# A change to a kernel

A Trainium2 kernel in Tile for eight cores. Each change is traced through the code before it is run; then its result is given, and at the end why.

## The inputs

From the reference program:

~~~python
kernel_name = 'mk_sandwich_d1_jaxref_r8_70da3d'
~~~

The reference program's inputs, by name, type and shape, before any split over the cores:

~~~text
L0_attn_x: bfloat16 [4, 512, 256]
L0_attn_Wqkv: bfloat16 [256, 768]
L0_attn_Wlr: bfloat16 [256, 12]
L0_attn_Wm: bfloat16 [256, 4]
L0_attn_bm: bfloat16 [4]
L0_attn_Ws: bfloat16 [256, 4]
L0_attn_bs: bfloat16 [4]
L0_attn_Wo: bfloat16 [256, 256]
L0_attn_w0: bfloat16 [4, 64, 64]
L0_attn_w1: bfloat16 [4, 64, 64]
L0_attn_w2: bfloat16 [4, 64, 64]
L0_attn_o_norm_g: bfloat16 [64]
L0_attn_qk_scale: bfloat16 [256, 2]
L0_attn_qk_offset: bfloat16 [256, 2]
L0_ffn_proj1: bfloat16 [1024, 256]
L0_ffn_proj1_bias: bfloat16 [1024]
L0_ffn_proj2: bfloat16 [256, 1024]
L0_ffn_proj2_bias: bfloat16 [256]
L0_ffn_gate_w: bfloat16 [256, 8]
~~~

## The kernel

This version passes the check below. Parts that the changes do not touch are left out, as marked.

~~~python
import math
import ml_dtypes
import numpy as np
import concourse.bass as bass
from concourse import mybir
F32, F16, BF16 = mybir.dt.float32, mybir.dt.float16, mybir.dt.bfloat16
ALU = mybir.AluOpType
ACT = mybir.ActivationFunctionType
AX = mybir.AxisListType
ET = mybir.EngineType
NS = [
    (4.0848, -6.8946, 2.927),
    (3.9505, -6.3029, 2.6377),
    (3.7418, -5.5913, 2.3037),
    (2.8769, -3.1427, 1.2046),
    (2.8366, -3.0525, 1.2012),
]
LR_INV = float(0.01 + np.log(-np.expm1(-0.01)))
GROUPS = [list(range(8))]
ORDER = (1, 2, 0)
SLOT = {1: 0, 2: 1, 0: 2}
US = (slice(0, 64), slice(64, 128))
def input_shard_spec():
    h = "hbm"
    return {
        "L0_attn_x": (("core_a", "core_b"), None, None),
        "L0_attn_Wlr": (None, h),
# ... lines 28 to 33 left out
        "L0_attn_w2": (h, None, None),
        "L0_attn_qk_scale": (h, None),
        "L0_attn_qk_offset": (h, None),
    }
class Filler:
    def __init__(self, active=30):
        self.now = 0.0
        self.queue = []
        self.active = active
        self.room = dict(a=0.0, d=0.0, p=0.0, g=0.0, c=0.0)
    def add(self, *gens):
        for g in gens:
            self.queue.append([g, self.now, None])
            self._peek(self.queue[-1])
    def push(self, g):
        self.add(g)
        return len(self.queue) - 1
    def _peek(self, e):
        e[2] = next(e[0], None)
        if e[2] is None:
            self.queue.remove(e)
            return False
        return True
    def _step(self, e):
        eng, cost = e[2][:2]
        extra = e[2][2] if len(e[2]) > 2 else 0
        e[1] = max(self.now, e[1]) + (cost + extra) / 1000 + (0.5 if eng == "p" else 0.4)
        self._peek(e)
    def slot(self, dt, a=0.45, d=0.42, p=0.4, g=0.9, c=1.0):
        for k, r in dict(a=a, d=d, p=p, g=g, c=c).items():
            self.room[k] = min(self.room[k] + r * dt * 1000, 300.0) if r else min(self.room[k], 0.0)
        for e in list(self.queue[: self.active]):
            while e in self.queue:
                if e[2][0] == "wait":
                    if not e[2][1]() or not self._peek(e):
                        break
                    continue
                eng, cost = e[2][:2]
                if e[1] > self.now or self.room[eng] <= 0:
                    break
                self.room[eng] -= cost
                self._step(e)
        self.now += dt
    def _try(self, e):
        while e in self.queue:
            if e[2][0] != "wait":
                self._step(e)
                return True
            if not e[2][1]():
                return False
            if not self._peek(e):
                return True
        return False
    def finish(self, *gens):
        idle = 0
        want = [e for g in gens for e in self.queue if e[0] is g]
        while any(e in self.queue for e in want):
            moved = False
            for e in want:
                if e in self.queue:
                    moved |= self._try(e)
            if not moved and not any([self._try(e) for e in list(self.queue)]):
                idle += 1
                assert idle < 20, "background work is stuck"
            else:
                idle = 0
            self.now += 0.2
def kernel(tc, ins, outs):
    nc = tc.nc
    pe, dve, act, pool, sp = nc.tensor, nc.vector, nc.scalar, nc.gpsimd, nc.sync
    I = {k[3:]: v[tuple(slice(None) for _ in v.shape)] for k, v in ins.items()}
    out = outs[0]
    eye = np.eye(128)
    est = np.concatenate([np.eye(64), np.eye(64)], 0)
    qi = np.arange(128)[:, None]
    kj = np.arange(128)[None, :]
# ... lines 110 to 116 left out
    cen = np.full((128, 2), -1.0 / 256)
    cb_np = np.concatenate([eye, e0_np, am, sel, cen], 1).astype(ml_dtypes.bfloat16)
    ch_np = np.concatenate([eye, est] + [(b / c) * est for a, b, c in NS[1:]], 1).astype(np.float16)
    cf_np = np.concatenate([a * est for a, b, c in NS] + [np.ones((128, 64))], 1).astype(np.float32)
    cb_d = nc.inline_tensor(cb_np, name="const_b")
    ch_d = nc.inline_tensor(ch_np, name="const_h")
    cf_d = nc.inline_tensor(cf_np, name="const_f")
    def mm(o, l, r, start=True, stop=True):
        return pe.matmul(o, l, r, start=start, stop=stop)
    def mm2(o, l, r, start=True, stop=True):
        for s in US:
            mm(o[s, :], l[s, :], r[s, :], start=start, stop=stop)
    with (
        tc.sbuf_pool(name="pers", bufs=1) as P1,
        tc.sbuf_pool(name="work", bufs=3) as WK,
        tc.psum_pool(name="ps", bufs=4) as PS,
        tc.manual_schedule(engines={ET.PE, ET.DVE, ET.Activation, ET.Pool, ET.SP}),
    ):
        F = Filler()
        slot = F.slot
        xb = P1.tile([128, 4, 256], BF16, name="xb")
        wq = P1.tile([128, 2, 394], BF16, name="wq")
        ch = P1.tile([128, 448], F16, name="ch")
        cb = P1.tile([128, 578], BF16, name="cb")
        cf = P1.tile([128, 384], F32, name="cf")
        wst = P1.tile([128, 3, 64], BF16, name="wst")
        wo = P1.tile([128, 2, 256], BF16, name="wo")
        qks = P1.tile([128, 4], BF16, name="qks")
        gbc = P1.tile([128, 64], BF16, name="gbc")
        bms = P1.tile([128, 4], BF16, name="bms")
        p1T = P1.tile([128, 2, 1024], BF16, name="p1T")
        p2r = P1.tile([128, 8, 256], BF16, name="p2r")
        p2n = P1.tile([128, 2, 1024], BF16, name="p2n")
        bias = P1.tile([128, 1280], BF16, name="bias")
        halfs = P1.tile([128, 8], F32, name="halfs")
        onesc = P1.tile([128, 1], F16, name="onesc")
        bias10 = P1.tile([128, 10], F32, name="bias10")
# ... lines 154 to 176 left out
        sp.dma_start(out=wo[:], in_=I["attn_Wo"].rearrange("(k p) f -> p k f", p=128))
        ident_h, est_h = ch[:, 0:128], ch[:, 128:192]
        bI = lambda i: ch[:, 192 + (i - 1) * 64 : 192 + i * 64]
        ident_b, e0 = cb[:, 0:128], cb[:, 128:256]
        amask = cb[:, 256:512]
        selb = cb[:, 512:576]
        negc = cb[:, 576:577]
        aI = lambda i: cf[:, i * 64 : (i + 1) * 64]
        ones_f = cf[:, 320:384]
        b1r, b2r = bias[:, 0:1024], bias[:, 1024:1280]
        WTs, W1bs = [], []
        for v in range(4):
            t0 = P1.tile([128, 128], BF16, name=f"wT0_{v}")
            t2 = P1.tile([128, 128], BF16, name=f"wT2_{v}")
            t1 = P1.tile([128, 128], BF16, name=f"w1b_{v}")
# ... lines 192 to 208 left out
        cbank = [PS.tile([128, 512], F32, name=f"cb{j}", tag=f"c{j}", bufs=1) for j in range(3)]
        spare = PS.tile([128, 512], F32, name="spare", tag="c3", bufs=1)
        banks = [0.0] * 4
        def chain_ps(j):
            return cbank[j][:, 0:64]
        def bank(shape, dt, name):
            return PS.tile(shape, dt, name=name, tag="m")
        def free():
            banks.append(F.now + 0.6)
        def reserve(force=False):
            if banks and (force or banks[0] <= F.now):
                banks.pop(0)
                return True
            return False
        bank_free = ("wait", reserve)
        def W(shape, dt, name):
            return WK.tile(shape, dt, name=name)
        def bc2(ap):
            return ap.rearrange("p (u d) -> p u d", u=2)
        def small_pow(dst, src, e, n, p=128):
            o = 0 if e > 0 else 4
            pool.tensor_tensor(dst, src, halfs[0:p, o : o + n], ALU.pow)
        xnT = P1.tile([128, 2, 512], F16, name="xnT")
        vraw = P1.tile([128, 4, 128], F16, name="vraw")
        smt = P1.tile([128, 4, 10], F32, name="smt")
        zkv = [P1.tile([128, 256], F16, name=f"zkv{c}") for c in range(4)]
        zT = [P1.tile([128, 2, 128], F16, name=f"zT{c}") for c in range(3)]
        qT = [P1.tile([128, 128], F16, name=f"qT{c}") for c in range(4)]
        hfk = [P1.tile([128, 2], F32, name=f"hfk{c}") for c in range(3)]
        psi = [P1.tile([128, 2], F32, name=f"psi{c}") for c in range(3)]
        lr = P1.tile([128, 4, 6], F32, name="lr")
        mmb = P1.tile([128, 4], F32, name="mmb")
        scl = P1.tile([128, 4, 2], F32, name="scl")
        kls = [[P1.tile([128, 128], F16, name=f"kl{c}_{j}") for j in range(3)] for c in range(3)]
        done = set()
        wait = lambda key: ("wait", lambda: key in done)
        mv0 = P1.tile([128, 2], F32, name="mv0")
        hr0 = P1.tile([128, 1], F32, name="hr0")
        r0 = P1.tile([128, 1], F32, name="r0")
        def project(c):
# ... lines 249 to 255 left out
            ve = W([128, 1], F32, "p_ve")
            dve.tensor_scalar(ve[:], mv[:, 1:2], 1e-5, None, ALU.add)
            yield "g", 505
            rs = W([128, 1], F32, "p_rs")
            small_pow(rs[:], ve[:], -0.5, 1)
            yield "d", 256
            xn = W([128, 256], F16, "p_xn")
            dve.tensor_scalar(xn[:], xb[:, c, :], mv[:, 0:1], rs[:], ALU.subtract, ALU.mult)
            yield bank_free
            yield "p", 214
            tp = bank([128, 2, 128], F16, "xtp")
            for k in range(2):
                pe.transpose(tp[:, k, :], xn[:, k * 128 : (k + 1) * 128], ident_h)
            yield "a", 264
            act.activation(xnT[:, :, c * 128 : (c + 1) * 128], tp[:], ACT.Copy)
            free()
            yield bank_free
            pq = bank([128, 266], F32, "pq")
            for k in range(2):
                yield "p", 222
                xc = xnT[:, k, c * 128 : (c + 1) * 128]
                mm(pq[:], xc, wq[:, k, 128:394], start=(k == 0), stop=(k == 1))
# ... lines 278 to 280 left out
            if c == 3:
# ... lines 282 to 284 left out
                done.add(("xnT", c))
                return
            yield "a", 264
            th = W([128, 256], F16, "p_th")
# ... lines 289 to 297 left out
            for u in range(2):
                yield "a", 240
                junk = W([128, 64], F32, "junk")
                act.activation(junk[:], z[:, US[u]], ACT.Square, scale=2.0, accum_out=ss[:, u : u + 1])
            yield "g", 664
            t2 = W([128, 2], F32, "p_t2")
            small_pow(t2[:], ss[:], 0.5, 2)
            yield "d", 70
            dve.tensor_scalar(t2[:], t2[:], 4e-5, None, ALU.add)
            yield "d", 80
            dve.reciprocal(hfk[c][:], t2[:])
            yield "d", 70
            dve.tensor_tensor(psi[c][:], hfk[c][:], hfk[c][:], ALU.mult)
            yield bank_free
            yield "p", 214
            tp = bank([128, 2, 128], F16, "ztp")
            for k in range(2):
                pe.transpose(tp[:, k, :], z[:, k * 128 : (k + 1) * 128], ident_h)
            yield "a", 264
            act.activation(zT[c][:], tp[:], ACT.Copy)
            free()
            done.add(("z", c))
        def first_rows():
            yield "d", 256
            xn = W([128, 256], F16, "p_xn")
            dve.tensor_scalar(xn[:], xb[:, 0, :], mv0[:, 0:1], r0[:], ALU.subtract, ALU.mult)
            yield bank_free
            yield "p", 214
            tp = bank([128, 2, 128], F16, "xtp")
            for k in range(2):
                pe.transpose(tp[:, k, :], xn[:, k * 128 : (k + 1) * 128], ident_h)
            yield "a", 264
            act.activation(xnT[:, :, 0:128], tp[:], ACT.Copy)
            free()
            yield bank_free
            yield "p", 214
            pv = bank([128, 128], F32, "pv0")
            for k in range(2):
                mm(pv[:], xnT[:, k, 0:128], wq[:, k, 256:384], start=(k == 0), stop=(k == 1))
            yield "a", 158
# ... lines 338 to 340 left out
        def queries(c0):
            for c in (c0, c0 + 1):
                yield wait(("xnT", c))
            yield bank_free
            pq = bank([128, 256], F32, "pqq")
            for i in range(2):
                yield "p", 214
# ... lines 348 to 370 left out
            yield "d", 270
            qn = W([128, 256], F16, "q_n")
            dve.tensor_tensor(
                qn[:].rearrange("p (g d) -> p g d", g=4),
                z[:].rearrange("p (g d) -> p g d", g=4),
                f[:].unsqueeze(2).to_broadcast([128, 4, 64]),
                ALU.mult,
            )
            yield bank_free
            yield "p", 214
            tp = bank([128, 2, 128], F16, "qqtp")
            for i in range(2):
                pe.transpose(tp[:, i, :], qn[:, i * 128 : (i + 1) * 128], ident_h)
            for i in range(2):
                yield "a", 158
                act.activation(qT[c0 + i][:], tp[:, i, :], ACT.Copy)
                done.add(("q", c0 + i))
            free()
        def rates(c0, c1):
            for c in range(c0, c1):
                yield wait(("smt", c))
            n = c1 - c0
            T = lambda nm: W([128, n, 6], F32, f"{nm}{n}")
            zl = smt[:, c0:c1, 0:6]
            yield "d", 75
            az = T("r_az")
            dve.scalar_tensor_tensor(az[:], zl, -1.0, zl, ALU.mult, ALU.max)
            yield "a", 100
            ex = T("r_ex")
            act.activation(ex[:], az[:], ACT.Exp, scale=-1.0)
            yield "d", 150
            den = T("r_den")
            dve.tensor_scalar(den[:], ex[:], 4.0, 6.0, ALU.mult, ALU.add)
            num = T("r_num")
            dve.scalar_tensor_tensor(num[:], ex[:], 6.0, ex[:], ALU.add, ALU.mult)
            yield "d", 160
            rd = T("r_rd")
            dve.reciprocal(rd[:], den[:])
            w = T("r_w")
            dve.tensor_scalar(w[:], ex[:], 1.0, None, ALU.add)
            yield "d", 75
            y = T("r_y")
            dve.tensor_tensor(y[:], num[:], rd[:], ALU.mult)
            yield "a", 100
            E = T("r_E")
            act.activation(E[:], y[:], ACT.Exp)
            yield "d", 150
            sm = T("r_sm")
            dve.tensor_tensor(sm[:], w[:], E[:], ALU.add)
            df = T("r_df")
            dve.tensor_tensor(df[:], w[:], E[:], ALU.subtract)
            yield "d", 180
            rs = T("r_rs")
            dve.reciprocal(rs[:], sm[:])
            yz = T("r_yz")
            dve.scalar_tensor_tensor(yz[:], zl, 0.0, y[:], ALU.max, ALU.add)
            yield "d", 75
            dq = T("r_dq")
            dve.tensor_tensor(dq[:], df[:], rs[:], ALU.mult)
            yield "d", 75
            dve.scalar_tensor_tensor(lr[:, c0:c1, :], dq[:], 2.0, yz[:], ALU.mult, ALU.add)
            for c in range(c0, c1):
                done.add(("lr", c))
        def weighted(c, e="d"):
            yield wait(("lr", c))
            yield wait(("z", c))
            eng = dve if e == "d" else pool
            lw = W([128, 6], F32, "lw")
            yield "d", 75
            dve.tensor_tensor(
                lw[:].rearrange("p (u i) -> p u i", u=2),
                lr[:, c, :].rearrange("p (u i) -> p u i", u=2),
                psi[c][:].unsqueeze(2).to_broadcast([128, 2, 3]),
                ALU.mult,
            )
            for j, src in ((1, 128), (2, 0), (0, 0)):
                yield e, 160 if e == "d" else 330
                eng.tensor_tensor(
                    bc2(kls[c][j][:]),
                    bc2(zkv[c][:, src : src + 128]),
                    lw[:, j::3].unsqueeze(2).to_broadcast([128, 2, 64]),
                    ALU.mult,
                )
            done.add(("kl", c))
        def gates(c):
            yield wait(("smt", c))
            yield "d", 75
            gl = W([128, 4], F32, "gl")
# ... lines 459 to 479 left out
        nrm = P1.tile([128, 3], F32, name="nrm")
        Wm = {j: wst[:, j, :] for j in range(3)}
        W1g = [P1.tile([128, 2, 128], BF16, name=f"w1g{v}") for v in range(4)]
        def place_T(v, j, wn):
            ta, tb = chain_ps(j), (cbank[1] if j == 0 else spare)[:, 0:64]
            mm(ta[US[0], :], wn[US[0], :], est_h[US[0], :])
            mm(tb[US[1], :], wn[US[1], :], est_h[US[1], :])
            dve.tensor_copy(WTs[v][j][0:64, 0:64], ta[0:64, :])
            act.activation(WTs[v][j][64:128, 64:128], tb[64:128, :], ACT.Copy)
        def init_norms():
            sqs = P1.tile([128, 3], F32, name="sqs")
            for j in range(3):
                yield "a", 240
                junk = W([128, 64], F32, "junk")
                act.activation(junk[:], wst[:, j, :], ACT.Square, accum_out=sqs[:, SLOT[j] : SLOT[j] + 1])
            yield "g", 823
            small_pow(nrm[:], sqs[:], -0.5, 3)
            done.add("nrm")
        Gp, GTp = {}, {}
        def update(c, last=(), early=(), kl0=()):
# ... lines 500 to 534 left out
            S = {}
            gs = {}
            for j in ORDER:
# ... lines 538 to 540 left out
                zb = P1.tile([128, 64], BF16, name=f"zb{j}_{v}")
# ... lines 542 to 546 left out
                act.activation(junk[:], zb[:], ACT.Square, accum_out=ssp[:, SLOT[j] : SLOT[j] + 1])
                S[j] = dict(Z=zb)
                GTp[j] = zb
            for j in ORDER:
                pA = chain_ps(j)
                mm2(pA, S[j]["Z"], S[j]["Z"])
# ... lines 553 to 562 left out
            dve.tensor_scalar(ssb[:], ss[:], 1e-14, 1.0 / b, ALU.add, ALU.mult)
            for j in ORDER:
                gs[j] = chain_ps(j)
                for s in US:
                    mm(gs[j][s, :], left[j][:, s], right[j][:, s])
            pBs = {}
            for j in ORDER:
                G = P1.tile([128, 64], F32, name=f"G{j}_{v}")
                if c == 0:
                    dve.tensor_copy(G[:], gs[j])
                else:
                    dve.scalar_tensor_tensor(G[:], Gp[j][:], mmb[:, c : c + 1], gs[j], ALU.mult, ALU.add)
                Gp[j] = G
                pBs[j] = chain_ps(j)
                mm2(pBs[j], S[j]["A"], S[j]["A"])
            for _ in range(4):
                F.slot(0.3, a=0.8, d=0.7, p=0.8, g=0, c=0)
            wb = W([128, 3], F32, "nwb")
            dve.scalar_tensor_tensor(wb[:], t1[:], 2e-7 / b, ssb[:], ALU.mult, ALU.add)
# ... lines 582 to 586 left out
            dve.reciprocal(s_[:], u[:])
            sl = lambda j: slice(SLOT[j], SLOT[j] + 1)
            for j in ORDER:
                S[j]["tmp"] = W([128, 64], F32, f"tm{j}")
                dve.scalar_tensor_tensor(S[j]["tmp"][:], S[j]["A"][:], bs2[:, sl(j)], aI(0), ALU.mult, ALU.add)
# ... lines 592 to 595 left out
                act.activation(S[j]["X"][:], Gp[j][:], ACT.Copy, scale=s_[:, sl(j)])
            for j in ORDER:
                S[j]["P"] = W([128, 64], F16, f"P{j}")
                dve.scalar_tensor_tensor(
                    S[j]["P"][:], pBs[j], cs4[:, sl(j)], S[j]["tmp"][:], ALU.mult, ALU.add
                )
            F.slot(0.3, a=0.3, d=0.3, p=0.6)
            F.slot(0.3, a=0.3, d=0.3, p=0.6)
            ssw = W([128, 3], F32, "ssw")
            wu = {}
            for i in range(5):
                a, b, cc_ = NS[i]
                gap = lambda: slot(0.2, g=0.9 if i < 4 else 0, c=1.0 if i < 3 else 0)
                if i == 3:
                    F.finish(*early)
                if i:
                    for j in ORDER:
                        Z = S[j]["Z"]
                        pA = chain_ps(j)
                        mm2(pA, Z, Z)
                        A = W([128, 64], F16, f"A{j}1")
                        act.activation(A[:], pA, ACT.Copy)
                        S[j]["A"] = A
                        gap()
                    for j in ORDER:
                        A = S[j]["A"]
                        pB = chain_ps(j)
                        Pm = W([128, 64], F16, f"P{j}")
                        mm2(pB, A, A, stop=False)
                        mm2(pB, A, bI(i), start=False)
                        dve.scalar_tensor_tensor(Pm[:], pB, cc_, aI(i), ALU.mult, ALU.add)
                        S[j]["P"] = Pm
                        gap()
                for j in ORDER:
                    Pm, X = S[j]["P"], S[j]["X"]
                    if i < 4:
# ... lines 632 to 634 left out
                        ZX = W([128, 2, 64], F16, f"ZX{j}")
                        if j == 0:
                            dve.tensor_copy(ZX[:], pZX)
                        else:
                            act.activation(ZX[:], pZX, ACT.Copy)
                        Z2, X2 = ZX[:, 0, :], ZX[:, 1, :]
                        S[j]["Z"], S[j]["X"] = Z2, X2
                        gap()
                    else:
                        pX = chain_ps(j)
                        mm2(pX, Pm, X)
# ... lines 646 to 648 left out
                        if j == 0:
# ... lines 650 to 652 left out
                            )
                        else:
                            act.activation(junk[:], wu[j][:], ACT.Square, accum_out=ssw[:, SLOT[j] : SLOT[j] + 1])
            t3 = W([128, 3], F32, "wt3")
            small_pow(t3[:], ssw[:], 0.5, 3)
            for _ in range(4):
                F.slot(0.25, a=0.9, d=0.8, p=0.9, g=0, c=0)
            u3 = W([128, 3], F32, "wu3")
            dve.scalar_tensor_tensor(u3[:], t3[:], 1e-5, nrm[:], ALU.add, ALU.mult)
            r3 = W([128, 3], F32, "wr3")
            dve.reciprocal(r3[:], u3[:])
            for gname in last:
                F.finish(gname)
            F.slot(0.3, a=0.6, d=0.5, p=0.6, g=0, c=0)
            v1 = c + 1
            wn = {}
            for j in (0, 2):
                wn[j] = W([128, 64], BF16, f"wn{j}")
                dve.tensor_scalar(wn[j][:], wu[j][:], r3[:, sl(j)], None, ALU.mult)
            for s in US:
                pool.tensor_scalar(W1bs[v1][s, s], wu[1][s, :], r3[s, sl(1)], 0.0, ALU.mult, ALU.add)
            for j in (0, 2):
                place_T(c + 1, j, wn[j])
            done.add(("W", c + 1))
            if c < 2:
                F.slot(0.3, a=0.6, d=0.3, p=0.6, g=0, c=0)
                F.slot(0.3, a=0.6, d=0.3, p=0.6, g=0, c=0)
            if c < 2:
                for j in range(3):
                    m = P1.tile([128, 64], F32, name=f"wm{j}_{c}")
                    Wm[j] = m[:]
                def masters(ms=dict(Wm)):
                    for j in range(3):
                        yield "g", 180
                        pool.tensor_scalar(ms[j], wu[j][:], r3[:, sl(j)], 0.0, ALU.mult, ALU.add)
                return masters()
        att = [None] * 4
        qsc = P1.tile([128, 4], F32, name="qsc")
        aqT = P1.tile([128, 2, 512], F16, name="aqT")
        def attn_proj(c0):
            for c in (c0, c0 + 1):
                yield wait(("xnT", c))
            if c0 == 0:
                yield "d", 70
# ... lines 697 to 700 left out
            for k in range(2):
                yield bank_free
                pa = bank([128, 256], F32, "pa")
                for kb in range(2):
                    yield "p", 213
# ... lines 706 to 715 left out
        def attention(c):
            yield wait(("aq", max(c - 1, 0)))
            yield wait(("aq", c))
            w0 = 128 if c == 0 else 0
            yield bank_free
            yield "p", 213
            pS = bank([128, 256], F32, "pS")
            mm(pS[:, w0:256], aqT[:, 0, c * 128 : (c + 1) * 128],
               aqT[:, 1, c * 128 - 128 + w0 : (c + 1) * 128], start=True, stop=False)
            yield "p", 213
            mm(pS[:, w0:256], ident_b, amask[:, w0:256], start=False, stop=True)
            yield "d", 330
            mx = W([128, 1], F32, "amx")
            dve.tensor_reduce(mx[:], pS[:, w0:256], AX.X, ALU.max, negate=True)
            yield "a", 450
            pr = W([128, 256], F16, "apr")
            rsum = W([128, 1], F32, "ars")
            act.activation(pr[:, w0:256], pS[:, w0:256], ACT.Exp, bias=mx[:], accum_out=rsum[:])
            free()
            yield "d", 70
            ri = W([128, 1], F32, "ari")
            dve.reciprocal(ri[:], rsum[:])
            yield bank_free
            yield "p", 214
            tp = bank([128, 2, 128], F16, "atp")
            ks = [1] if c == 0 else [0, 1]
            for k in ks:
                pe.transpose(tp[:, k, :], pr[:, k * 128 : (k + 1) * 128], ident_h)
            yield "a", 264
            prT = W([128, 2, 128], F16, "aprT")
            act.activation(prT[:, ks[0] : 2, :], tp[:, ks[0] : 2, :], ACT.Copy)
            free()
            yield bank_free
            yield "p", 214
            pv = bank([128, 128], F32, "apv")
            for k in ks:
                mm(pv[:], prT[:, k, :], vraw[:, c - 1 + k, :], start=(k == ks[0]), stop=(k == 1))
            yield "a", 250
            at = P1.tile([128, 128], F32, name=f"att{c}")
            act.activation(at[:], pv[:], ACT.Copy, scale=ri[:])
            free()
            att[c] = at
            done.add(("att", c))
        rv = [P1.tile([128, 128], BF16, name=f"rv{c}") for c in range(4)]
        def ttt_out(c):
            v = c
            yield wait(("q", c))
            yield wait(("W", c))
            yield bank_free
            yield "p", 107
            tp = bank([128, 128], BF16, "w1tp")
            pe.transpose(tp[:], W1bs[v][:], ident_b)
            yield "a", 158
            act.activation(W1g[v][:, 0, :], tp[:], ACT.Copy)
            yield "d", 135
            dve.tensor_tensor(
                bc2(W1g[v][:, 1, :]), bc2(tp[:]), gbc[:].unsqueeze(1).to_broadcast([128, 2, 64]), ALU.mult
            )
            free()
            yield bank_free
            yield "p", 214
            pg = bank([128, 256], F32, "pog")
            mm(pg[:, 0:128], WTs[v][0][:], qT[c][:])
            mm(pg[:, 128:256], WTs[v][2][:], qT[c][:])
# ... lines 780 to 790 left out
            yield "p", 213
            po = bank([128, 256], F32, "po")
            mm(po[:], gh[:], W1g[v][:].rearrange("p a b -> p (a b)"))
            ss = W([128, 2], F32, "oss")
            for u in range(2):
                yield "a", 200
                junk = W([128, 64], F32, "junk")
                act.activation(junk[:], po[:, US[u]], ACT.Square, accum_out=ss[:, u : u + 1])
            yield "d", 70
            dve.tensor_scalar(ss[:], ss[:], 1.0 / 64, 1e-5, ALU.mult, ALU.add)
            yield "g", 664
            r = W([128, 2], F32, "or")
            small_pow(r[:], ss[:], -0.5, 2)
            yield wait(("gates", c))
            yield wait(("att", c))
            yield "d", 70
            dve.tensor_tensor(r[:], r[:], scl[:, c, :], ALU.mult)
            yield "d", 270
            o = W([128, 128], BF16, "o")
            for u in range(2):
                dve.scalar_tensor_tensor(
                    o[:, US[u]], po[:, 128 + u * 64 : 192 + u * 64], r[:, u : u + 1], att[c][:, US[u]],
                    ALU.mult, ALU.add,
                )
            free()
            yield "c", 1500, 700
            with tc.collective(replica_groups=GROUPS, shared_outs=[rv[c][:]], sems=1) as cc:
                inc = cc.remote_dma_broadcast_einops(
                    rv[c][:], o[:], remote_sem=cc.sems[0], rearrange="R (S i) d -> S (R i) d"
                )
                cc.wait_inc(cc.sems[0], inc, acquire=[rv[c][:]])
            done.add(("rv", c))
        p2T = P1.tile([128, 8, 256], F16, name="p2T")
        woc = P1.tile([128, 2, 256], F16, name="woc")
        b2c = P1.tile([128, 256], F16, name="b2c")
        def ffn_weights():
# ... lines 827 to 843 left out
            yield bank_free
            pm = bank([128, 8], F32, "pm")
            for b in range(8):
                if b % 2 == 0:
# ... lines 848 to 851 left out
            m = P1.tile([128, 8], F32, name="w_m")
# ... lines 853 to 858 left out
        xres = P1.tile([128, 2, 256], F32, name="xres")
        xr = P1.tile([128, 1024], BF16, name="xr")
        def residual():
# ... lines 862 to 868 left out
            for p in range(2):
                yield bank_free
                px = bank([128, 256], F32, "pxr")
                for i in range(2):
                    yield "p", 213
                    mm(px[US[i], :], selb, xr[:, (2 * p + i) * 256 : (2 * p + i + 1) * 256])
                yield "a", 264
                act.activation(xres[:, p, :], px[:], ACT.Copy)
                free()
            done.add("xres")
        fin = P1.tile([128, 2, 256], BF16, name="fin")
        alls = [P1.tile([128, 8, 256], BF16, name=f"all{p}") for p in range(2)]
        oT = [P1.tile([128, 2, 2, 4, 16], BF16, name=f"oT{p}") for p in range(2)]
        def row_rstd(src):
# ... lines 883 to 888 left out
            ve = W([128, 1], F32, "f_ve")
            dve.tensor_scalar(ve[:], mv[:, 1:2], 1e-5, None, ALU.add)
            yield "g", 505
            rs = W([128, 1], F32, "f_rs")
            small_pow(rs[:], ve[:], -0.5, 1)
            return mv, rs
        def receive(c):
            yield wait(("rv", c))
            yield bank_free
            yield "p", 107
            tp = bank([128, 128], BF16, "rtp")
            pe.transpose(tp[:], rv[c][:], ident_b)
            yield "d", 135
            dve.tensor_copy(oT[c // 2][:, :, c % 2, :, :], tp[:].rearrange("p (b h i) -> p h b i", b=4, h=2))
            free()
            done.add(("oT", c))
        def ffn(p):
            for key in ("weights", "xres", ("oT", 2 * p), ("oT", 2 * p + 1)):
                yield wait(key)
            yield bank_free
            py = bank([128, 256], F32, "py")
            for k in range(2):
                yield "p", 213
# ... lines 912 to 916 left out
            x1 = P1.tile([128, 256], F32, name=f"x1_{p}")
            dve.scalar_tensor_tensor(x1[:], py[:], rs[:], xres[:, p, :], ALU.mult, ALU.add)
            free()
            yield "d", 335
            mv, rs = yield from row_rstd(x1[:])
            yield "d", 323
            x2 = W([128, 256], BF16, "x2")
            dve.tensor_scalar(x2[:], x1[:], mv[:, 0:1], rs[:], ALU.subtract, ALU.mult)
            yield bank_free
            yield "p", 214
            tp = bank([128, 2, 128], BF16, "x2tp")
            for k in range(2):
                pe.transpose(tp[:, k, :], x2[:, k * 128 : (k + 1) * 128], ident_b)
            yield "a", 264
            x2T = W([128, 2, 128], BF16, "x2T")
            act.activation(x2T[:], tp[:], ACT.Copy)
            free()
            hT = P1.tile([128, 8, 128], BF16, name=f"hT{p}")
            for half in range(2):
                yield bank_free
                phh = bank([128, 4, 128], F32, "phh")
                for b in range(4):
                    yield "p", 321
                    cols = slice((half * 4 + b) * 128, (half * 4 + b + 1) * 128)
                    mm(phh[:, b, :], b1r[:, cols], e0, start=True, stop=False)
                    for k in range(2):
                        mm(phh[:, b, :], p1T[:, k, cols], x2T[:, k, :], start=False, stop=(k == 1))
                yield "a", 478
                act.activation(hT[:, half * 4 : half * 4 + 4, :], phh[:], ACT.Gelu)
                free()
            yield bank_free
            yield "p", 213
            pf = bank([128, 256], F32, "pf")
            mm(pf[:], e0, b2c[:], start=True, stop=False)
            for b in range(8):
                yield "p", 213
                mm(pf[:], hT[:, b, :], p2T[:, b, :], start=False, stop=(b == 7))
            yield "d", 331
            mv, rs = yield from row_rstd(pf[:])
# ... lines 956 to 963 left out
                cc.wait_inc(cc.sems[0], inc, acquire=[alls[p][:]])
            dst = out.rearrange("b (c s i) e -> c b i s e", c=4, s=8)
            for c in range(2):
                for b_ in range(4):
                    (sp if p == 0 or b_ % 2 else act).dma_start(
                        out=dst[2 * p + c, b_], in_=alls[p][c * 64 + b_ * 16 : c * 64 + (b_ + 1) * 16, :, :]
                    )
        nc.scalar.preload_act_table_set("exp_and_others")
        rt0, wt0, pr1 = rates(0, 1), weighted(0), project(1)
        hs = lambda dt: slot(dt, a=0.7, d=0.7, p=0.7, g=0, c=0)
        st = W([128, 6], F32, "p_st")
        dve.bn_stats(st[:], xb[:, 0, :])
        dve.bn_aggr(mv0[:], st[:])
        xc = P1.tile([128, 256], F16, name="xc")
        dve.tensor_scalar(xc[:], xb[:, 0, :], mv0[:, 0:1], None, ALU.subtract)
        ve = P1.tile([128, 1], F32, name="ve0")
        dve.tensor_scalar(ve[:], mv0[:, 1:2], 1e-5, 4.0, ALU.add, ALU.mult)
        sd2 = P1.tile([128, 1], F32, name="sd2")
        small_pow(sd2[:], ve[:], 0.5, 1)
        xcT = P1.tile([128, 2, 128], F16, name="xcT")
        tps = [(cbank[0], spare)[k][:, 0:128] for k in range(2)]
        for k in range(2):
            mm(tps[k], xc[:, k * 128 : (k + 1) * 128], ident_h)
        act.activation(xcT[:, 0, :], tps[0], ACT.Copy)
        dve.tensor_copy(xcT[:, 1, :], tps[1])
# ... lines 989 to 995 left out
        for k in range(2):
            mm(psm, xcT[:, k, :], wq[:, k, 384:394], start=(k == 0), stop=(k == 1))
        F.now = 4.5
        F.add(pr1)
        hs(0.3)
        th = W([128, 256], F16, "p_th")
        z = zkv[0]
# ... lines 1003 to 1007 left out
        F.add(rt0, wt0)
        F.queue.sort(key=lambda e: e[0] is pr1)
        hs(0.2)
        sq = W([128, 128], F32, "sq0")
        act.activation(sq[:], z[:, 0:128], ACT.Square, scale=2.0)
        tps = [(cbank[0], spare)[k][:, 0:128] for k in range(2)]
        mm(tps[0], z[:, 0:128], ident_h)
        hs(0.2)
        dve.scalar_tensor_tensor(z[:, 128:256], th[:, 128:256], 1.0, pqs[1], ALU.add, ALU.mult)
        mm(tps[1], z[:, 128:256], ident_h)
        ss = W([128, 2], F32, "p_ss")
        dve.tensor_reduce(ss[:], bc2(sq[:]), AX.X, ALU.add)
        t2 = W([128, 2], F32, "p_t2")
        small_pow(t2[:], ss[:], 0.5, 2)
        act.activation(zT[0][:, 0, :], tps[0], ACT.Copy)
        hs(0.2)
        act.activation(zT[0][:, 1, :], tps[1], ACT.Copy)
        hs(0.2)
        for j in (2, 0):
            place_T(0, j, wst[:, j, :])
            hs(0.2)
        for s in US:
            pool.tensor_copy(W1bs[0][s, s], wst[s, 1, :])
        hs(0.2)
        hs(0.2)
        u2 = W([128, 2], F32, "p_u2")
        dve.scalar_tensor_tensor(u2[:], sd2[:].to_broadcast([128, 2]), 2e-5, t2[:], ALU.mult, ALU.add)
        hs(0.2)
        dve.reciprocal(hfk[0][:], u2[:])
        hs(0.2)
        dve.tensor_scalar(psi[0][:], hfk[0][:], hr0[:], 2.0, ALU.mult, ALU.mult)
        dve.tensor_tensor(psi[0][:], psi[0][:], hfk[0][:], ALU.mult)
        done.add(("z", 0))
        done.add(("W", 0))
        hs(0.2)
        pr = [pr1] + [project(c) for c in range(2, 4)]
        rt1, rt2 = rates(1, 2), rates(2, 3)
        wt1, wt2 = weighted(1), weighted(2)
        inn = init_norms()
        gt = [gates(c) for c in range(4)]
        fr, aq0, aq2 = first_rows(), attn_proj(0), attn_proj(2)
        at = [attention(c) for c in range(4)]
        q0, q2 = queries(0), queries(2)
        to = [ttt_out(c) for c in range(4)]
        rs_, fw = residual(), ffn_weights()
        rc = [receive(c) for c in range(4)]
        ff = [ffn(0), ffn(1)]
        F.add(rt1, gt[1], wt1, inn, pr[1], fr, rt2, gt[2], wt2, pr[2], aq0, at[0], q0, gt[0], to[0])
        m = update(0, last=(pr[0], rt1, gt[1], wt1, inn), kl0=(rt0, wt0))
        F.add(rs_, at[1], to[1], aq2, at[2], at[3], q2, gt[3], fw, rc[0], rc[1])
        F.queue.insert(0, F.queue.pop(F.push(m)))
        m2 = update(1, last=(pr[1], rt2, gt[2], wt2), early=(m,))
        F.add(to[2], ff[0], rc[2])
        F.queue.insert(0, F.queue.pop(F.push(m2)))
        update(2, early=(m2,))
        F.add(to[3], rc[3], ff[1])
        F.finish(q2, gt[3], at[3], to[3])
        F.finish(*[e[0] for e in list(F.queue)])
~~~

## The check

Each version is built for the chip and then run in the instruction-level simulator with its race detector on. The run must end, and the outputs must be finite and agree with the reference within bounds. A version can fail by a data race, a semaphore race, a deadlock, NaN or inf, wrong values, a read of memory that it has not written, or a refusal by the build. The simulator fills memory that was never written with NaN and refuses most reads of bytes that still belong to an earlier tile. Tile gives a tile its slot at its first write; tiles of one tag take their slots in the order in which the code first writes them, while other ready work may be reordered; a deadlock over slots is found when the kernel is built.

## Change 1, to the kernel above

~~~diff
--- before.py
+++ after.py
@@ -40,7 +40,7 @@
         self.now = 0.0
         self.queue = []
         self.active = active
-        self.room = dict(a=0.0, d=0.0, p=0.0, g=0.0, c=0.0)
+        self.room = dict(a=0.0, d=0.0, p=0.0, t=0.0, g=0.0, c=0.0)
     def add(self, *gens):
         for g in gens:
             self.queue.append([g, self.now, None])
@@ -57,10 +57,10 @@
     def _step(self, e):
         eng, cost = e[2][:2]
         extra = e[2][2] if len(e[2]) > 2 else 0
-        e[1] = max(self.now, e[1]) + (cost + extra) / 1000 + (0.5 if eng == "p" else 0.4)
+        e[1] = max(self.now, e[1]) + (cost + extra) / 1000 + (0.5 if eng in "pt" else 0.4)
         self._peek(e)
-    def slot(self, dt, a=0.45, d=0.42, p=0.4, g=0.9, c=1.0):
-        for k, r in dict(a=a, d=d, p=p, g=g, c=c).items():
+    def slot(self, dt, a=0.45, d=0.42, p=0.0, t=0.3, g=0.9, c=1.0):
+        for k, r in dict(a=a, d=d, p=p, t=t, g=g, c=c).items():
             self.room[k] = min(self.room[k] + r * dt * 1000, 300.0) if r else min(self.room[k], 0.0)
         for e in list(self.queue[: self.active]):
             while e in self.queue:
@@ -74,30 +74,15 @@
                 self.room[eng] -= cost
                 self._step(e)
         self.now += dt
-    def _try(self, e):
-        while e in self.queue:
-            if e[2][0] != "wait":
-                self._step(e)
-                return True
-            if not e[2][1]():
-                return False
-            if not self._peek(e):
-                return True
-        return False
     def finish(self, *gens):
-        idle = 0
         want = [e for g in gens for e in self.queue if e[0] is g]
+        rest = [e for e in self.queue if e not in want]
+        self.queue[:] = want + rest
+        n = 0
         while any(e in self.queue for e in want):
-            moved = False
-            for e in want:
-                if e in self.queue:
-                    moved |= self._try(e)
-            if not moved and not any([self._try(e) for e in list(self.queue)]):
-                idle += 1
-                assert idle < 20, "background work is stuck"
-            else:
-                idle = 0
-            self.now += 0.2
+            self.slot(0.1, a=0.9, d=0.9, p=0.9, t=0.9, g=1.0, c=1.0)
+            n += 1
+            assert n < 2000, "background work is stuck"
 def kernel(tc, ins, outs):
     nc = tc.nc
     pe, dve, act, pool, sp = nc.tensor, nc.vector, nc.scalar, nc.gpsimd, nc.sync
@@ -123,6 +108,11 @@
     cf_d = nc.inline_tensor(cf_np, name="const_f")
     def mm(o, l, r, start=True, stop=True):
         return pe.matmul(o, l, r, start=start, stop=stop)
+    def turn(o, i, e):
+        for d in range(2):
+            for j in range(2):
+                k = (j + d) % 2
+                mm(o[US[k], US[j]], i[US[j], US[k]], e[US[j], :])
     def mm2(o, l, r, start=True, stop=True):
         for s in US:
             mm(o[s, :], l[s, :], r[s, :], start=start, stop=stop)
@@ -262,10 +252,10 @@
             xn = W([128, 256], F16, "p_xn")
             dve.tensor_scalar(xn[:], xb[:, c, :], mv[:, 0:1], rs[:], ALU.subtract, ALU.mult)
             yield bank_free
-            yield "p", 214
-            tp = bank([128, 2, 128], F16, "xtp")
+            yield "t", 214
+            tp = bank([128, 2, 128], F32, "xtp")
             for k in range(2):
-                pe.transpose(tp[:, k, :], xn[:, k * 128 : (k + 1) * 128], ident_h)
+                turn(tp[:, k, :], xn[:, k * 128 : (k + 1) * 128], est_h)
             yield "a", 264
             act.activation(xnT[:, :, c * 128 : (c + 1) * 128], tp[:], ACT.Copy)
             free()
@@ -309,10 +299,10 @@
             yield "d", 70
             dve.tensor_tensor(psi[c][:], hfk[c][:], hfk[c][:], ALU.mult)
             yield bank_free
-            yield "p", 214
-            tp = bank([128, 2, 128], F16, "ztp")
+            yield "t", 214
+            tp = bank([128, 2, 128], F32, "ztp")
             for k in range(2):
-                pe.transpose(tp[:, k, :], z[:, k * 128 : (k + 1) * 128], ident_h)
+                turn(tp[:, k, :], z[:, k * 128 : (k + 1) * 128], est_h)
             yield "a", 264
             act.activation(zT[c][:], tp[:], ACT.Copy)
             free()
@@ -322,10 +312,10 @@
             xn = W([128, 256], F16, "p_xn")
             dve.tensor_scalar(xn[:], xb[:, 0, :], mv0[:, 0:1], r0[:], ALU.subtract, ALU.mult)
             yield bank_free
-            yield "p", 214
-            tp = bank([128, 2, 128], F16, "xtp")
+            yield "t", 214
+            tp = bank([128, 2, 128], F32, "xtp")
             for k in range(2):
-                pe.transpose(tp[:, k, :], xn[:, k * 128 : (k + 1) * 128], ident_h)
+                turn(tp[:, k, :], xn[:, k * 128 : (k + 1) * 128], est_h)
             yield "a", 264
             act.activation(xnT[:, :, 0:128], tp[:], ACT.Copy)
             free()
@@ -377,10 +367,10 @@
                 ALU.mult,
             )
             yield bank_free
-            yield "p", 214
-            tp = bank([128, 2, 128], F16, "qqtp")
+            yield "t", 214
+            tp = bank([128, 2, 128], F32, "qqtp")
             for i in range(2):
-                pe.transpose(tp[:, i, :], qn[:, i * 128 : (i + 1) * 128], ident_h)
+                turn(tp[:, i, :], qn[:, i * 128 : (i + 1) * 128], est_h)
             for i in range(2):
                 yield "a", 158
                 act.activation(qT[c0 + i][:], tp[:, i, :], ACT.Copy)
@@ -605,7 +595,7 @@
             wu = {}
             for i in range(5):
                 a, b, cc_ = NS[i]
-                gap = lambda: slot(0.2, g=0.9 if i < 4 else 0, c=1.0 if i < 3 else 0)
+                gap = lambda p=0.0: slot(0.2, p=p, g=0.9 if i < 4 else 0, c=1.0 if i < 3 else 0)
                 if i == 3:
                     F.finish(*early)
                 if i:
@@ -616,7 +606,7 @@
                         A = W([128, 64], F16, f"A{j}1")
                         act.activation(A[:], pA, ACT.Copy)
                         S[j]["A"] = A
-                        gap()
+                        gap(1.8 if j == ORDER[-1] else 0.0)
                     for j in ORDER:
                         A = S[j]["A"]
                         pB = chain_ps(j)
@@ -737,10 +727,10 @@
             dve.reciprocal(ri[:], rsum[:])
             yield bank_free
             yield "p", 214
-            tp = bank([128, 2, 128], F16, "atp")
+            tp = bank([128, 2, 128], F32, "atp")
             ks = [1] if c == 0 else [0, 1]
             for k in ks:
-                pe.transpose(tp[:, k, :], pr[:, k * 128 : (k + 1) * 128], ident_h)
+                turn(tp[:, k, :], pr[:, k * 128 : (k + 1) * 128], est_h)
             yield "a", 264
             prT = W([128, 2, 128], F16, "aprT")
             act.activation(prT[:, ks[0] : 2, :], tp[:, ks[0] : 2, :], ACT.Copy)
@@ -762,9 +752,9 @@
             yield wait(("q", c))
             yield wait(("W", c))
             yield bank_free
-            yield "p", 107
-            tp = bank([128, 128], BF16, "w1tp")
-            pe.transpose(tp[:], W1bs[v][:], ident_b)
+            yield "t", 107
+            tp = bank([128, 128], F32, "w1tp")
+            turn(tp[:], W1bs[v][:], est_h)
             yield "a", 158
             act.activation(W1g[v][:, 0, :], tp[:], ACT.Copy)
             yield "d", 135
@@ -895,9 +885,9 @@
         def receive(c):
             yield wait(("rv", c))
             yield bank_free
-            yield "p", 107
-            tp = bank([128, 128], BF16, "rtp")
-            pe.transpose(tp[:], rv[c][:], ident_b)
+            yield "t", 107
+            tp = bank([128, 128], F32, "rtp")
+            turn(tp[:], rv[c][:], est_h)
             yield "d", 135
             dve.tensor_copy(oT[c // 2][:, :, c % 2, :, :], tp[:].rearrange("p (b h i) -> p h b i", b=4, h=2))
             free()
@@ -923,10 +913,10 @@
             x2 = W([128, 256], BF16, "x2")
             dve.tensor_scalar(x2[:], x1[:], mv[:, 0:1], rs[:], ALU.subtract, ALU.mult)
             yield bank_free
-            yield "p", 214
-            tp = bank([128, 2, 128], BF16, "x2tp")
+            yield "t", 214
+            tp = bank([128, 2, 128], F32, "x2tp")
             for k in range(2):
-                pe.transpose(tp[:, k, :], x2[:, k * 128 : (k + 1) * 128], ident_b)
+                turn(tp[:, k, :], x2[:, k * 128 : (k + 1) * 128], est_h)
             yield "a", 264
             x2T = W([128, 2, 128], BF16, "x2T")
             act.activation(x2T[:], tp[:], ACT.Copy)
@@ -970,7 +960,7 @@
                     )
         nc.scalar.preload_act_table_set("exp_and_others")
         rt0, wt0, pr1 = rates(0, 1), weighted(0), project(1)
-        hs = lambda dt: slot(dt, a=0.7, d=0.7, p=0.7, g=0, c=0)
+        hs = lambda dt: slot(dt, a=0.7, d=0.7, p=0.7, t=0.7, g=0, c=0)
         st = W([128, 6], F32, "p_st")
         dve.bn_stats(st[:], xb[:, 0, :])
         dve.bn_aggr(mv0[:], st[:])
@@ -1061,5 +1051,5 @@
         F.queue.insert(0, F.queue.pop(F.push(m2)))
         update(2, early=(m2,))
         F.add(to[3], rc[3], ff[1])
-        F.finish(q2, gt[3], at[3], to[3])
+        F.finish(to[3], rc[3], ff[1])
         F.finish(*[e[0] for e in list(F.queue)])
~~~

### Trace

1. The hunks in order.
 - `room` gains a key `t`; `_step` adds 0.5 for engines in "pt".
 - `slot` gets `p=0.0, t=0.3` as defaults.
 - `_try` goes; `finish` moves the wanted entries to the front and loops `self.slot(0.1, ...)`, at most 2000 times.
 - New helper `turn(o, i, e)`: four matmuls on 64-row and 64-column blocks.
 - `xtp` (two places), `ztp`, `qqtp`, `atp`, `x2tp`: F32 `[128, 2, 128]` tiles of tag "m", written by `turn` with `est_h`. `w1tp`, `rtp`: F32 `[128, 128]`, the same way.
 - `gap` takes a `p`; the last j of the A loop passes 1.8. `hs` gets `t=0.7`.
 - The first of the two final `finish` calls names `to[3], rc[3], ff[1]`.

2. Values of `turn`. The call is `mm(o[US[k], US[j]], i[US[j], US[k]], e[US[j], :])`. For j=0, k=1 the stationary block is i[0:64, 64:128], the moving block is est rows 0:64 (a 64×64 identity), and the output is o[64:128, 0:64]. Element (64+m, n) becomes i[n, 64+m], which is the transpose. For j=1, k=0 the moving block is est rows 64:128, again an identity, since `est` stacks two eyes. All four blocks cover the 128×128 output once, so values and coverage are right.

3. Operand rules. `tp` at `[128, 2, 128]` F32 is 1024 bytes per partition, below the 2 KiB bank. Row start 64j agrees for both inputs, and the output starts at partition 64k. A bf16 stationary operand with the F16 identity (`W1bs`, `rv`, `x2`) is the pairing that `place_T` already makes with `wn` in BF16 and `est_h`. The readers take F32 PSUM, legal on ScalarE and VectorE. No refusal follows here.

4. Bits in PSUM. Each matmul has `start=True`, which clears the written-bits of the whole bank over its quadrants. Data stay, and no block is added to later, so a cleared bit harms nothing. Block (j=0, k=1) followed by (j=1, k=1) in the other order loses no bytes either.

5. Do the four writes of one `turn` meet in a bank? With d outer and j inner the (j, k) sequence is (0,0), (1,1), (0,1), (1,0). Row tile is j, column tile is k, and all go to one bank.
 - First to second: row tiles 0 and 1, output partitions 0:64 and 64:128. Different quadrants; this is the shape of `mm2`.
 - Second to third: row tile 1 then row tile 0, both writing partitions 64:128 of the same bank, at columns 64:128 and 0:64.
 - Third to fourth: partitions 64:128, then 0:64. Disjoint quadrants.
 - The fourth against the first of the next `turn` (k=1 of `xtp`): row tile 1 then row tile 0, both on partitions 0:64 of the same bank.

6. Is the second-to-third pair ordered? Both are on the PE queue with no semaphore between. The Trainium skill's PSUM page says that different row tiles cannot access one bank at the same time, that software has to keep them apart, and that two TensorE writes from different row tiles of one tiling mode into one bank × quadrant raise the collision error. Its TensorE page shows matmuls on different row groups running concurrently, starting about 4 ns apart, while 64 columns take tens of ns. The start and end order in the queue therefore does not separate their writes. Disjoint columns do not help, since the conflict is by bank and quadrant.

7. Could Tile insert an order? Two TensorE instructions receive queue order only, which suffices except across row tiles. Both blocks lie in one tile `tp`, so nothing puts them in separate banks. `place_T` shows the contrast: its two row tiles go to `ta` and `tb`, distinct banks, and also distinct quadrants. The old `pe.transpose` used all 128 rows, a single row tile. The suspicion stands, for every call of `turn`, the first being `xtp` in `project(1)` or `first_rows`.

8. Does `finish` still end? A wanted entry may wait on `bank_free`; `reserve` needs `banks[0] <= F.now`, and `now` grows by 0.1 each trip. Room rises by 90 per trip for a, d, p, t and 100 for g and c. The item `yield "c", 1500, 700` drives room c down by 1500, repaid in about 15 trips. 2000 trips are 200 µs of model time, far more than one batch of work needs.

9. Does the cut at `active=30` strand a dependency? The first batch adds 15 to the three entries `pr1`, `rt0`, `wt0`. The second adds 11 and `m`, after `update(0)` finished at least its `last` list of 5. That leaves at most 25. Later additions of a few follow further finishes, so the slice covers the queue's dependencies as far as the printed lines tell.

10. Can banks run dry? `attention` frees `pS` and `tp` before it asks again. `ttt_out` holds `po` over `wait(("att", c))`; only four such holders at once would block `attention`. `to[3]` waits on ("W", 3), set late, and at[0] to at[3] were queued long before. The middle of `ttt_out` is partly left out, so this is not fully closed, but no blocking is shown.

11. Slots of tag-shared work tiles: `apr` and `ari` have three buffers and four `attention` generators. Queue order gives at[0] each "p" turn before at[3], so four live at once is unlikely under `p=0.0` starvation; no printed line forces it.

12. Weighing. The scheduler changes look able to finish, and the transposes are numerically right. The fault met first is the pair (1,1), (0,1) in `turn`: two row tiles writing one bank and the same quadrants with nothing between them, on every call. A PSUM bank conflict is forecast. The doubt left is whether the check treats two back-to-back TensorE writes to disjoint columns as a conflict.

Verdict before the run: it fails with a data race (chance of passing: 36 in 100).

### Result

The version failed with a data race.

~~~text
concourse.bass_interp.WorkerRaceCondition: Worker process crashed during simulation: 1 (exit code 1), 2 (exit code 1), 3 (exit code 1), 4 (exit code 1), 5 (exit code 1), 6 (exit code 1), 7 (exit code 1), 8 (exit code 1)
Worker 1 raised bass_rust.PsumBankConflict: PSUM bank conflict (core 0): PE WRITE(xtp_357) and the earlier PE WRITE(xtp_357) both use PSUM bank 4, partitions 64-95, and nothing orders them: the earlier instruction is PE instruction #40 and engine PE is only synchronized with PE instructions through #36. PSUM collision: two Tensor Engine matmuls from different row tiles (stationary operands at SBUF partitions 64 and 0, tiling mode 64x64) write the same PSUM bank quadrant (partitions 64-127 and 64-127) without ordering. The PE array runs different row tiles of one tiling mode concurrently; on tr [cut]
Prior Instruction I-359 :  PE Matmult out=[dt.float32@xtp_357_set+16448:[[256, 64], [1, 64]]] in=[dt.float16@ch_107_set+28800:[[448, 64], [1, 64]], dt.float16@p_xn_347_set+16448:[[256, 64], [1, 64]]] start_tensor_calc=True stop_tensor_calc=True tile_size=(64, 64) tile_position=(64, 64) ldweights=False  layer=timed_kernel
Current Instruction I-360 :  PE Matmult out=[dt.float32@xtp_357_set+16384:[[256, 64], [1, 64]]] in=[dt.float16@ch_107_set+128:[[448, 64], [1, 64]], dt.float16@p_xn_347_set+64:[[256, 64], [1, 64]]] start_tensor_calc=True stop_tensor_calc=True tile_size=(64, 64) tile_position=(0, 64) ldweights=False  layer=timed_kernel
Prior Instruction Traceback:
File "kernel.py", line 1046, in kernel
m = update(0, last=(pr[0], rt1, gt[1], wt1, inn), kl0=(rt0, wt0))
File "kernel.py", line 513, in update
F.finish(*kl0)
File "kernel.py", line 83, in finish
self.slot(0.1, a=0.9, d=0.9, p=0.9, t=0.9, g=1.0, c=1.0)
~~~

## Trying a fix

Steps 5 to 7 found this: I-359 at tile position (64, 64) and I-360 at (0, 64) are the (1, 1) and (0, 1) blocks of `turn`, writing `xtp_357` in bank 4, partitions 64-127. One full-row matmul per transpose supplies a single row tile at all eight sites.

~~~diff
--- before.py
+++ after.py
@@ -110,8 +110,5 @@
         return pe.matmul(o, l, r, start=start, stop=stop)
     def turn(o, i, e):
-        for d in range(2):
-            for j in range(2):
-                k = (j + d) % 2
-                mm(o[US[k], US[j]], i[US[j], US[k]], e[US[j], :])
+        mm(o, i, e)
     def mm2(o, l, r, start=True, stop=True):
         for s in US:
@@ -256,5 +253,5 @@
             tp = bank([128, 2, 128], F32, "xtp")
             for k in range(2):
-                turn(tp[:, k, :], xn[:, k * 128 : (k + 1) * 128], est_h)
+                turn(tp[:, k, :], xn[:, k * 128 : (k + 1) * 128], ident_h)
             yield "a", 264
             act.activation(xnT[:, :, c * 128 : (c + 1) * 128], tp[:], ACT.Copy)
@@ -303,5 +300,5 @@
             tp = bank([128, 2, 128], F32, "ztp")
             for k in range(2):
-                turn(tp[:, k, :], z[:, k * 128 : (k + 1) * 128], est_h)
+                turn(tp[:, k, :], z[:, k * 128 : (k + 1) * 128], ident_h)
             yield "a", 264
             act.activation(zT[c][:], tp[:], ACT.Copy)
@@ -316,5 +313,5 @@
             tp = bank([128, 2, 128], F32, "xtp")
             for k in range(2):
-                turn(tp[:, k, :], xn[:, k * 128 : (k + 1) * 128], est_h)
+                turn(tp[:, k, :], xn[:, k * 128 : (k + 1) * 128], ident_h)
             yield "a", 264
             act.activation(xnT[:, :, 0:128], tp[:], ACT.Copy)
@@ -371,5 +368,5 @@
             tp = bank([128, 2, 128], F32, "qqtp")
             for i in range(2):
-                turn(tp[:, i, :], qn[:, i * 128 : (i + 1) * 128], est_h)
+                turn(tp[:, i, :], qn[:, i * 128 : (i + 1) * 128], ident_h)
             for i in range(2):
                 yield "a", 158
@@ -731,5 +728,5 @@
             ks = [1] if c == 0 else [0, 1]
             for k in ks:
-                turn(tp[:, k, :], pr[:, k * 128 : (k + 1) * 128], est_h)
+                turn(tp[:, k, :], pr[:, k * 128 : (k + 1) * 128], ident_h)
             yield "a", 264
             prT = W([128, 2, 128], F16, "aprT")
@@ -755,5 +752,5 @@
             yield "t", 107
             tp = bank([128, 128], F32, "w1tp")
-            turn(tp[:], W1bs[v][:], est_h)
+            turn(tp[:], W1bs[v][:], ident_h)
             yield "a", 158
             act.activation(W1g[v][:, 0, :], tp[:], ACT.Copy)
@@ -888,5 +885,5 @@
             yield "t", 107
             tp = bank([128, 128], F32, "rtp")
-            turn(tp[:], rv[c][:], est_h)
+            turn(tp[:], rv[c][:], ident_h)
             yield "d", 135
             dve.tensor_copy(oT[c // 2][:, :, c % 2, :, :], tp[:].rearrange("p (b h i) -> p h b i", b=4, h=2))
@@ -917,5 +914,5 @@
             tp = bank([128, 2, 128], F32, "x2tp")
             for k in range(2):
-                turn(tp[:, k, :], x2[:, k * 128 : (k + 1) * 128], est_h)
+                turn(tp[:, k, :], x2[:, k * 128 : (k + 1) * 128], ident_h)
             yield "a", 264
             x2T = W([128, 2, 128], BF16, "x2T")
~~~

Each transpose now contracts all 128 rows with `ident_h`, as the opening code already does into `tps`, so no two row tiles share its bank. Output stays F32 and element (m, n) is still i[n, m]. The failing version was already built and reached simulation, and the patch leaves the filler's yields, costs and tile allocations alone, so slot trouble is unlikely. A later race or value error that the first one hid remains possible. Chance of passing: 87 in 100.

The patched version passed the check.

The pass confirms the cause and cures the fault: each transpose has one row tile. It was not run on a chip. The F32 outputs, the `t` room and the new `finish` stay; the split into 64×64 blocks is given up, and with it any overlap of different row tiles inside a transpose. The run tests all eight sites together, so no single one is proven alone, and no other printed place needs mending.

## Why change 1 failed

The deciding rule stands in the Trainium skill's PSUM page: software must order the writes of different row tiles of one tiling mode to one bank quadrant, or give them separate banks or quadrants. Before the change, each `pe.transpose` used all 128 rows, so queue order was enough. A chip would be harmed: that page measured error 1004 at four or more fp32 columns per matmul, and each block has 64. This kernel on a chip: not run.

The trace in hindsight. The forecast was right. Step 6 decided it, on the pair that step 5 had listed as second to third, in `xtp` as step 7 expected. Step 5 leaves out one pair within a single `turn`: the first and fourth blocks also put row tiles 0 and 1 on partitions 0:64.

The result settles the doubt in step 12: the checker does count disjoint columns of one quadrant as a conflict. The patched version keeps the new `finish`, `p=0.0` and every yield and tile allocation, so its pass shows that the background work ends and that banks and work-tile slots suffice as scheduled. That bears out the outcomes of steps 8 to 11, though step 10 rested partly on left-out lines of `ttt_out`, and step 11 on a guess about queue order. No second fault showed.

To carry over. When a full 128-row transpose is split into row-tiled matmuls, list the row tile, bank and output quadrant of each block in issue order. Two blocks from different row tiles of one tiling mode on one bank quadrant need an ordering beyond queue order, or else separate banks or quadrants, even at disjoint columns.
